# Relational graph layer with feed-forward block and top-two expert routing

A Trainium2 kernel in raw Bass, and a series of changes to it. Each change is traced through the code, then its result is given.

The kernel multiplies node features by a self weight and four relation weights on TensorE, stores the relation rows in DRAM, and gathers them per edge chunk through GPSIMD. VectorE builds one-hot selectors from the step tables and adds each step's TensorE product into `agg`, in rings of 12 steps. Norms and a GELU feed-forward block follow in a loop over pairs of node tiles, and then 35 expert slot tiles run in rings of `MR = 5` before the two results per node are combined. Each engine runs its own instruction stream, and explicit semaphores order them. PSUM is one `ps` tensor of eight banks of 512 fp32 columns, which the phases reuse.

## The inputs

The reference program's inputs, by name, type and shape:

~~~text
x: float32 [1250, 512]
src: int32 [20000]
dst: int32 [20000]
edge_type_4: int32 [20000]
edge_weight: float32 [20000]
L0_gnn_W_self: float32 [512, 512]
L0_gnn_b_self: float32 [512]
L0_gnn_W_rel: float32 [4, 512, 512]
L0_gnn_b_rel: float32 [4, 512]
L0_gnn_ln1_g: float32 [512]
L0_gnn_ln1_b: float32 [512]
L0_gnn_ln2_g: float32 [512]
L0_gnn_ln2_b: float32 [512]
L0_gnn_W_ffn1: float32 [512, 1024]
L0_gnn_b_ffn1: float32 [1024]
L0_gnn_W_ffn2: float32 [1024, 512]
L0_gnn_b_ffn2: float32 [512]
L0_ffn_router_w: float32 [16, 512]
L0_ffn_router_b: float32 [16]
L0_ffn_w1: float32 [16, 256, 512]
L0_ffn_b1: float32 [16, 256]
L0_ffn_w2: float32 [16, 512, 256]
L0_ffn_b2: float32 [16, 512]
~~~

## The kernel

This version passes the check below. Parts that the changes do not touch are left out, as marked.

~~~python
from contextlib import ExitStack
import concourse.bass as bass
from concourse import mybir
F32 = mybir.dt.float32
BF16 = mybir.dt.bfloat16
I32 = mybir.dt.int32
U32 = mybir.dt.uint32
ALU = mybir.AluOpType
ACT = mybir.ActivationFunctionType
AX = mybir.AxisListType
ds = bass.ds
P = 128
D = 512
KD = D // P
NODES = 1250
NT = -(-NODES // P)
NP = NT * P
EDGES = 20000
EC = -(-EDGES // P)
ECP = EC + 1
REL = 4
FF = 1024
KF = FF // P
EPS = 1e-5
GROUP = 4
RING = 3 * GROUP
FAST = -(-(EC + NT - 1) // RING)
ALL = -(-EC * NT // RING)
PAIRS = (ALL + 1) * RING
PIECE = PAIRS // 4
AW = D + 2
BLOCK_SHIFT = 7
EXPERTS = 16
EF = 256
KE = EF // P
SLOT_TILES = (2 * NP + EXPERTS * (P - 1)) // P
EW = KD * EF + KE * D + KE
MR = 5
assert SLOT_TILES % MR == 0 and PAIRS % 4 == 0 and NT % 2 == 0
V_SELF, V_REL, V_G1, V_B1, V_G2, V_B2, V_F2, NV = 0, 1, 5, 6, 7, 8, 9, 10
def several(nc, engine, table, most):
    _, values = nc.values_load_multi_w_load_instructions(
        table, engines=(engine,), min_val=0, max_val=most,
        skip_runtime_bounds_check_because="the table is worked out from sums that stay within the bounds")
    return values
class Turn:
    def __init__(self, eng, sem, first, step):
        self.eng, self.sem, self.step = eng, sem, step
        self.reg = eng.alloc_register()
        eng.reg_mov(self.reg, first)
    def wait(self):
        self.eng.wait_ge(self.sem, self.reg)
        self.eng.reg_add(self.reg, self.reg, self.step)
class Steps:
    def __init__(self, sem):
        self.sem, self.n, self.at, self.per = sem, 0, None, 0
    def loop(self, it, per):
        self.at, self.per, self.first = it, per, self.n
    def end(self, trips):
        assert self.n - self.first == self.per, (self.n - self.first, self.per)
        self.n = self.first + self.per * trips
        self.at = None
    def did(self, ins):
        ins.then_inc(self.sem, 1)
        self.n += 1
    def now(self):
        return self.n if self.at is None else self.at * self.per + self.n
def program(nc, x, src, dst, typ, wgt, w_self, w_rel, vecs, w1, w2, bf1, rwT, rb, experts, eb2, out):
    ctx = ExitStack()
    with ctx:
        def sb(name, shape, dt=F32):
            return ctx.enter_context(nc.sbuf_tensor(name, shape, dt))
        def sem(name):
            return ctx.enter_context(nc.semaphore(name))
        msg = nc.dram_tensor("msg", (REL * NP, D), F32, kind="Internal").ap()
        xslot = nc.dram_tensor("xslot", (SLOT_TILES * P, D), F32, kind="Internal").ap()
        yslot = nc.dram_tensor("yslot", (SLOT_TILES * P, D), F32, kind="Internal").ap()
# ... lines 78 to 98 left out
        lohi = sb("lohi", [P, 2, 2])
        npc = sb("npc", [P, 2])
        s_end = sb("s_end", [P, 2])
        s_beg = sb("s_beg", [P, 2])
        a_off = sb("a_off", [P, 2])
        npair = sb("npair", [1, 2], I32)
        steps = sb("steps", [33, PAIRS], I32)
        ctab = steps[0:1, :]
        btab = steps[32:33, :]
        st = sb("st", [P, NT, 6])
        mv = sb("mv", [P, NT, 2])
        var = sb("var", [P, NT])
        rs = sb("rs", [P, NT])
        mhalf = sb("mhalf", [P, NT])
        sm = sb("sm", [P, 2, 8])
# ... lines 114 to 118 left out
        ps = ctx.enter_context(nc.psum_tensor("ps", [P, 8 * D], F32))
        def flat(ap):
            return ap.rearrange("p a b -> p (a b)")
        def flat_rows(ap):
            return ap.rearrange("a p n -> (a p) n")
        def bank(i, a=0, n=D):
            return ps[:, i * D + a:i * D + a + n]
# ... lines 126 to 133 left out
        HB = PAIRS // 2
        def bfrow(i):
            return greg[:, i * HB:(i + 1) * HB].bitcast(BF16)
# ... lines 137 to 147 left out
        R = NT * EXPERTS
        xs = greg[:, 0:MR * D].rearrange("p (u n) -> p u n", u=MR)
        ys = greg[:, MR * D:2 * MR * D].rearrange("p (u n) -> p u n", u=MR)
        SCR = (0, 1, 2, 0, 1)
        xsT = treg[:, 0:3 * D].rearrange("p (s k n) -> p s k n", s=3, k=KD)
        ehT = treg[:, 3 * D:3 * D + 3 * EF].rearrange("p (s k n) -> p s k n", s=3, k=KE)
        yg = greg[:, 0:8 * D].rearrange("p (u c n) -> p u c n", u=4, c=2)
        rt = treg[:, 12 * D:15 * D]
        def rslot(i, n=R):
            return rt[:, i * R:i * R + n].rearrange("p (t e) -> p t e", e=EXPERTS) if n == R else rt[:, i * R:i * R + n]
        e1 = rslot(0)
        e2 = rslot(1)
        rank = rslot(2)
        prod = rslot(3)
# ... lines 162 to 205 left out
        s_sel = sem("one_hot_ready")
        s_mm = sem("step_product")
        s_sums = sem("sums_written")
        s_aggd = sem("aggregated")
        s_ffw = sem("ffn_weights_in")
        c_dve = sem("node_dve_step")
        c_var = sem("node_variance")
        c_rs = sem("node_one_over_sigma")
        c_pool = sem("node_pool_step")
        c_x1 = sem("x1_ready")
        c_x1T = sem("x1_transposed")
        c_x1Tc = sem("x1_transposed_in_sbuf")
        c_x1b = sem("x1_plus_bias")
# ... lines 219 to 247 left out
        e_yt = sem("expert_product_taken")
        e_out = [sem(f"slot_rows_out{u}") for u in range(MR)]
        f_g = [sem(f"results_gathered{u}") for u in range(4)]
        f_dve = sem("combine_step")
        f_done = sem("tile_combined")
        f_out = sem("out_written")
        msg_t = msg.rearrange("(r t p) d -> (r t) p d", r=REL, p=P)
        xslot_t = xslot.rearrange("(t p) d -> t p d", p=P)
        yslot_t = yslot.rearrange("(t p) d -> t p d", p=P)
        block = ctx.enter_context(nc.Block())
        @block.sync
        def _(sp):
            for a, b in ((dst_i, dst), (src_i, src), (typ_i, typ)):
                sp.dma_start(a[:, :], b).then_inc(s_edge, 16)
            sp.dma_start(w_e[:, :], wgt).then_inc(s_edge, 16)
            sp.dma_start(x_res[:, :, :], x.rearrange("(t p) d -> p t d", p=P)).then_inc(s_x, 16)
            sp.dma_start(ws_v, w_self.rearrange("(k p) n -> p k n", p=P)).then_inc(s_wself, 16)
            sp.wait_ge(s_wself, 16)
            for r in range(REL):
                sp.dma_start(wr_v[:, r * KD * D:(r + 1) * KD * D].rearrange("p (k n) -> p k n", k=KD),
                             w_rel[r].rearrange("(k p) n -> p k n", p=P)).then_inc(s_wrel, 16)
                sp.wait_ge(s_wrel, 16 * (r + 1))
            with sp.Fori(0, REL) as r:
                for t in range(NT):
                    sp.wait_ge(s_evac, r * NT + (NT + t + 1))
                    sp.dma_start(msg_t[ds(r * NT + t, 1), :, :].rearrange("a p d -> (a p) d"),
                                 stage[:, t % 5, :]).then_inc(s_tab[t % 5], 16)
            sp.wait_ge(s_prod, NT * (REL + 1))
            sp.dma_start(w1_v, w1.rearrange("(k p) n -> p k n", p=P)).then_inc(s_ffw, 16)
            sp.dma_start(w2_v, w2.rearrange("(k p) n -> p k n", p=P)).then_inc(s_ffw, 16)
            sp.wait_ge(c_f, NT)
            sp.wait_ge(d_tab, 1)
            def load_w(t, u):
                e = sp.value_load(texp[0:1, ds(t, 1)], min_val=0, max_val=EXPERTS - 1)
                sp.dma_start(ew_v[:, u, :], flat_rows(experts[ds(e, 1), :, :])).then_inc(e_w[u], 16)
            def load_x(t, u):
                sp.dma_start(xs[:, u, :], flat_rows(xslot_t[ds(t, 1), :, :])).then_inc(e_x[u], 16)
            def store(t, u):
                sp.wait_ge(e_yt, t + 1)
                sp.dma_start(flat_rows(yslot_t[ds(t, 1), :, :]), ys[:, u, :]).then_inc(e_out[u], 16)
            for u in range(MR):
                load_w(u, u)
            sp.wait_ge(d_sc, 16 * 2 * NT)
            for u in range(MR):
                load_x(u, u)
            with sp.Fori(0, SLOT_TILES // MR - 1) as it:
                for u in range(MR):
                    store(it * MR + u, u)
                    load_w(it * MR + (u + MR), u)
                    load_x(it * MR + (u + MR), u)
            for u in range(MR):
                store(SLOT_TILES - MR + u, u)
            for t in range(NT):
                sp.wait_ge(f_done, t + 1)
                sp.dma_start(out.rearrange("(t p) d -> t p d", p=P)[t], x_res[:, t, :]).then_inc(f_out, 16)
            sp.wait_ge(f_out, 16 * NT)
        @block.gpsimd
        def _(pool):
# ... lines 306 to 348 left out
            def gathers(it0, it1):
                with pool.Fori(it0, it1) as it:
                    for g in range(3):
                        for u in range(g * GROUP, (g + 1) * GROUP):
                            nc.gpsimd.indirect_dma_start(
                                gath[:, u, :], None, msg,
                                bass.IndirectOffsetOnAxis(ap=row_i[:, u:u + 1], axis=0)).then_inc(s_gath[u], 16)
                        next_group.wait()
            gathers(0, FAST)
            n = pool.value_load(npair[0:1, 0:1], min_val=1, max_val=EC * NT)
# ... lines 359 to 361 left out
            def power(s):
                pool.wait_ge(c_var, cp.now() + 1)
                cp.n += 1
                nc.gpsimd.tensor_tensor(sm[:, s, 3:4], sm[:, s, 2:3], mhalf[:, 0:1], ALU.pow).then_inc(c_rs, 1)
            x1_there = Turn(pool, c_x1, 1, 1)
            def first_norm(it):
                for s in range(2):
                    power(s)
                for s in range(2):
                    x1_there.wait()
                    t = it * 2 + s
                    nc.gpsimd.tensor_tensor(flat(work[:, ds(t, 1), :]), x1[:, s, :], vec[:, V_F2, :],
                                            ALU.add).then_inc(c_x1b, 1)
            def other_norms():
                for _ in range(2):
                    for s in range(2):
                        power(s)
# ... lines 379 to 387 left out
            pool.wait_ge(d_pos, 1)
            pool.wait_ge(s_zero, 16)
            for t in range(NT):
                for c in range(2):
# ... lines 392 to 394 left out
            for u in range(MR):
                pool.wait_ge(e_out[u], 16 * SLOT_TILES // MR)
            for t in range(NT):
                if t >= 4:
                    pool.wait_ge(f_done, t - 3)
                for c in range(2):
                    nc.gpsimd.indirect_dma_start(
                        yg[:, t % 4, c, :], None, yslot,
                        bass.IndirectOffsetOnAxis(ap=pos_i[:, 2 * t + c:2 * t + c + 1], axis=0)).then_inc(f_g[t % 4], 16)
        @block.scalar
        def _(act):
            act.dma_start(vec[:, :, :], vecs.rearrange("v d -> (v d)").partition_broadcast(P)
                          .rearrange("p (v d) -> p v d", v=NV)).then_inc(s_vec, 16)
            act.dma_start(bf1_s[:, :], bf1).then_inc(s_ffw, 16)
            act.dma_start(rw_s[:, :, :], rwT.rearrange("(k p) e -> p k e", p=P)).then_inc(s_ffw, 16)
            act.dma_start(rb_s[:, :], rb.partition_broadcast(P)).then_inc(s_ffw, 16)
            act.dma_start(eb2_s[:, :], eb2).then_inc(s_ffw, 16)
            for t in range(NT):
                act.wait_ge(s_xnT, t + 1)
                nc.scalar.copy(xT[:, t, :, :].rearrange("p k n -> p (k n)"), bank(5 + t % 3)).then_inc(s_xTc, 1)
            act.wait_ge(s_sums, GROUP)
            act.dma_start(xslot.rearrange("(t p) d -> p t d", p=P),
                          agg[:, 0:D].unsqueeze(1).to_broadcast([P, SLOT_TILES, D])).then_inc(s_zero, 16)
            for q in range(8):
                act.wait_ge(s_tabp, q + 1)
                tab, p0 = (ctab, 0) if q < 4 else (btab, 32)
                nc.scalar.copy(tab[:, (q % 4) * PIECE:(q % 4 + 1) * PIECE],
                               ps[p0:p0 + 1, (5 + q % 2) * D:(5 + q % 2) * D + PIECE])\
                    .then_inc(s_tabc, 1)
            act.wait_ge(s_tabc, 8)
            act.wait_ge(s_etab, 3)
            def lay_out(c, u):
                nc.scalar.copy(dw[:, u, :], dstw[:, ds(c, 1), :].rearrange("p a b -> p (a b)"))
                return nc.scalar.copy(row_i[:, u:u + 1], erow[:, ds(c, 1)])
            def chunks_from(i):
                return several(nc, mybir.EngineType.Activation, ctab[:, ds(i, RING)], EC)
            cs = chunks_from(0)
            for g in range(3):
                for u in range(GROUP):
                    last = lay_out(cs[g * GROUP + u], g * GROUP + u)
                last.then_inc(s_idx, 1)
            group_added = Turn(act, s_sums, 2 * GROUP, GROUP)
            def indices(it0, it1):
                with act.Fori(it0, it1) as it:
                    cs = chunks_from((it + 1) * RING)
                    for g in range(3):
                        group_added.wait()
                        for u in range(GROUP):
                            last = lay_out(cs[g * GROUP + u], g * GROUP + u)
                        last.then_inc(s_idx, 1)
            indices(0, FAST)
            n = act.value_load(npair[0:1, 0:1], min_val=1, max_val=EC * NT)
            with act.If(n > FAST * RING):
                indices(FAST, ALL)
            act.wait_ge(s_ffw, 16 * 6)
            act.wait_ge(s_aggd, 1)
            def copy_x1T(it):
                for s in range(2):
                    act.wait_ge(c_x1T, it * 2 + (s + 1))
                    nc.scalar.copy(x1T[:, :, s, :], bank(s).rearrange("p (k n) -> p k n", k=KD)).then_inc(c_x1Tc, 1)
            def hidden(it):
                if not isinstance(it, int) or it > 0:
                    act.wait_ge(c_f, it * 2)
                for f in range(KF):
                    act.wait_ge(c_h, it * KF + (f + 1))
                    nc.scalar.activation(hT[:, f, :], bank(4 + f % 4, 0, 2 * P), ACT.Gelu,
                                         bias=bf1_s[:, f:f + 1]).then_inc(c_g, 1)
            def copy_xmT(it):
                for s in range(2):
                    act.wait_ge(c_xmT, it * 2 + (s + 1))
                    nc.scalar.copy(xmT[:, s, :, :].rearrange("p k n -> p (k n)"), bank(4 + s)).then_inc(c_xmTc, 1)
            logits_there = Turn(act, c_lg, 1, 1)
            def copy_logits(it):
                for s in range(2):
                    logits_there.wait()
                    nc.scalar.copy(flat(lg[:, ds(it * 2 + s, 1), :]), bank(6 + s, 0, EXPERTS)).then_inc(c_lgt, 1)
            copy_x1T(0)
            hidden(0)
# ... lines 473 to 479 left out
            for it in (NT // 2 - 2, NT // 2 - 1):
                copy_xmT(it)
                copy_logits(it)
            act.wait_ge(d_lg0, 1)
            nc.scalar.activation(lg[:, :, :], lg[:, :, :], ACT.Exp).then_inc(d_ex, 1)
            for t in range(NT):
                act.wait_ge(d_gT, t + 1)
                nc.scalar.copy(gT[:, t, :], ps[0:EXPERTS, (2 + t % 2) * D:(2 + t % 2) * D + P]).then_inc(d_gTc, 1)
            def expert(t, u):
                m = SCR[u]
                act.wait_ge(e_xT, t + 1)
                nc.scalar.copy(xsT[:, m, :, :].rearrange("p k n -> p (k n)"), bank(m)).then_inc(e_xTc, 1)
                act.wait_ge(e_h, t + 1)
                for f in range(KE):
                    nc.scalar.activation(ehT[:, m, f, :], bank(6 + u % 2, f * P, P), ACT.Gelu,
                                         bias=ew_v[:, u, EW - KE + f:EW - KE + f + 1]).then_inc(e_g, 1)
            with act.Fori(0, SLOT_TILES // MR) as it:
                for u in range(MR):
                    expert(it * MR + u, u)
        @block.tensor
        def _(pe):
            pe.wait_ge(s_cst, 7)
            pe.wait_ge(s_blk, 1)
            nc.tensor.transpose(bank(7, 0, P), blk_f[:, 0:P], ident[:, :])
            nc.tensor.transpose(ps[0:EC - P, 7 * D + P:7 * D + 2 * P], blk_f[:, P:EC], ident[:, :]).then_inc(s_blkT, 1)
            pe.wait_ge(s_npc, 2)
            rest = EC - P
            nc.tensor.matmul(bank(7, 256, 1), tri_incl[:, :], npc[:, 0:1], start=True, stop=True)
            nc.tensor.matmul(ps[0:rest, 7 * D + 257:7 * D + 258], ones[:, 0:rest], npc[:, 0:1], start=True, stop=False)
            nc.tensor.matmul(ps[0:rest, 7 * D + 257:7 * D + 258], tri_incl[0:rest, 0:rest], npc[0:rest, 1:2],
                             start=False, stop=True)
            nc.tensor.matmul(bank(7, 258, 1), ones[:, :], npc[:, 0:1], start=True, stop=False)
            nc.tensor.matmul(bank(7, 258, 1), ones[0:rest, :], npc[0:rest, 1:2], start=False, stop=True)\
                .then_inc(s_pre, 1)
            for t in range(NT):
                pe.wait_ge(s_xn, t + 1)
                if t == 2:
                    pe.wait_ge(s_off, 1)
                if t >= 3:
                    pe.wait_ge(s_xTc, t - 2)
                for k in range(KD):
                    tr = nc.tensor.transpose(bank(5 + t % 3, k * P, P), work[:, t, k * P:(k + 1) * P], ident[:, :])
                tr.then_inc(s_xnT, 1)
            pe.wait_ge(s_wself, 16)
            for t in range(NT):
                pe.wait_ge(s_xTc, t + 1)
                if t >= 5:
                    pe.wait_ge(s_evac, t - 4)
                for k in range(KD):
                    mm = nc.tensor.matmul(bank(t % 5), xT[:, t, k, :], ws_v[:, k, :], start=(k == 0), stop=(k == KD - 1))
                mm.then_inc(s_prod, 1)
            pe.wait_ge(s_mask, 2)
            for q in range(8):
                if q >= 2:
                    pe.wait_ge(s_tabc, q - 1)
                m = le_end if q < 4 else in_blk
                p0 = 0 if q < 4 else 32
                o = ps[p0:p0 + 1, (5 + q % 2) * D:(5 + q % 2) * D + PIECE]
                c = slice((q % 4) * PIECE, (q % 4 + 1) * PIECE)
                nc.tensor.matmul(o, ones_bf[:, 0:1], m[0][:, c], start=True, stop=False)
                nc.tensor.matmul(o, ones_bf[0:rest, 0:1], m[1][0:rest, c], start=False, stop=True).then_inc(s_tabp, 1)
            with pe.Fori(0, REL) as r:
                pe.wait_ge(s_wrel, r * 16 + 16)
                for t in range(NT):
                    pe.wait_ge(s_evac, r * NT + (NT + t - 4))
                    for k in range(KD):
                        mm = nc.tensor.matmul(bank(t % 5), xT[:, t, k, :], wr_v[:, ds(r * (KD * D) + k * D, D)],
                                              start=(k == 0), stop=(k == KD - 1))
                    mm.then_inc(s_prod, 1)
            pe.wait_ge(s_evac, NT * (REL + 1))
            pe.wait_ge(s_tabc, 8)
            def sums(it0, it1):
                with pe.Fori(it0, it1) as it:
                    for u in range(RING):
                        pe.wait_ge(s_gath[u], it * 16 + 16)
                        pe.wait_ge(s_sel, it * RING + (u + 1))
                        pe.wait_ge(s_sums, it * RING + (u + 1))
                        b = 2 * (u % GROUP)
                        nc.tensor.matmul(bank(b), sel[:, u, :], gath[:, u, :], start=True, stop=True)
                        nc.tensor.matmul(bank(b + 1, 0, 1), sel[:, u, :], ones[:, 0:1], start=True, stop=True)\
                            .then_inc(s_mm, 1)
# ... lines 561 to 566 left out
            def turn_x1(it):
                for s in range(2):
                    pe.wait_ge(c_x1, it * 2 + (s + 1))
                    for k in range(KD):
                        tr = nc.tensor.transpose(bank(s, k * P, P), x1[:, s, k * P:(k + 1) * P], ident[:, :])
                    tr.then_inc(c_x1T, 1)
            def ffn(it, first=False):
                for f in range(KF):
                    if f == 0:
# ... lines 576 to 578 left out
                    for k in range(KD):
                        mm = nc.tensor.matmul(bank(4 + f % 4, 0, 2 * P), w1_v[:, k, f * P:(f + 1) * P],
                                              x1T[:, k, :, :].rearrange("p s n -> p (s n)"),
                                              start=(k == 0), stop=(k == KD - 1))
                    mm.then_inc(c_h, 1)
                for s in range(2):
                    if not first:
                        pe.wait_ge(c_ft, it * 2 + (s - 1))
                    for f in range(KF):
                        if s == 0:
                            pe.wait_ge(c_g, it * KF + (f + 1))
                        mm = nc.tensor.matmul(bank(2 + s), hT[:, f, s * P:(s + 1) * P], w2_v[:, f, :],
                                              start=(f == 0), stop=(f == KF - 1))
                    mm.then_inc(c_f, 1)
            def turn_xm(it):
                for s in range(2):
                    pe.wait_ge(c_xm, it * 2 + (s + 1))
                    for k in range(KD):
                        tr = nc.tensor.transpose(bank(4 + s, k * P, P), xm[:, s, k * P:(k + 1) * P], ident[:, :])
                    tr.then_inc(c_xmT, 1)
            def logits(it):
                for s in range(2):
                    pe.wait_ge(c_xmTc, it * 2 + (s + 1))
                    for k in range(KD):
                        mm = nc.tensor.matmul(bank(6 + s, 0, EXPERTS), xmT[:, s, k, :], rw_s[:, k, :],
                                              start=(k == 0), stop=(k == KD - 1))
                    mm.then_inc(c_lg, 1)
                pe.wait_ge(c_lgt, it * 2 + 2)
            turn_x1(0)
# ... lines 608 to 619 left out
            nc.tensor.matmul(bank(0, 0, R), tri_bf[:, :], oh_bf, start=True, stop=True)
            nc.tensor.matmul(bank(1, 0, R), ones_bf[:, :], oh_bf, start=True, stop=True).then_inc(d_cnt, 1)
            pe.wait_ge(d_gall, 1)
            for t in range(NT):
# ... lines 624 to 627 left out
            for t in range(NT):
                pe.wait_ge(d_gTc, t + 1)
                if t >= 4:
                    pe.wait_ge(d_b2t, t - 3)
                nc.tensor.matmul(bank(4 + t % 4), gT[:, t, :], eb2_s[:, :], start=True, stop=True).then_inc(d_b2, 1)
            pe.wait_ge(d_b2t, NT)
            def ahead(sem_, val):
                if not isinstance(val, int) or val > 0:
                    pe.wait_ge(sem_, val)
            def first_product(t, u, nth):
                m = SCR[u]
                pe.wait_ge(e_x[u], nth)
                ahead(e_xTc, t - 1)
                for k in range(KD):
                    tr = nc.tensor.transpose(bank(m, k * P, P), xs[:, u, k * P:(k + 1) * P], ident[:, :])
                tr.then_inc(e_xT, 1)
                pe.wait_ge(e_w[u], nth)
                pe.wait_ge(e_xTc, t + 1)
                ahead(e_g, t * KE)
                for f in range(KE):
                    for k in range(KD):
                        mm = nc.tensor.matmul(bank(6 + u % 2, f * P, P),
                                              ew_v[:, u, k * EF + f * P:k * EF + (f + 1) * P], xsT[:, m, k, :],
                                              start=(k == 0), stop=(k == KD - 1))
                mm.then_inc(e_h, 1)
            def second_product(t, u):
                m = SCR[u]
                pe.wait_ge(e_g, t * KE + KE)
                ahead(e_yt, t - 1)
                for f in range(KE):
                    mm = nc.tensor.matmul(bank(3 + m), ehT[:, m, f, :],
                                          ew_v[:, u, KD * EF + f * D:KD * EF + (f + 1) * D],
                                          start=(f == 0), stop=(f == KE - 1))
                mm.then_inc(e_y, 1)
            def expert_tiles(it, last=False):
                for u in range(MR):
                    if u < MR - 1:
                        first_product(it * MR + (u + 1), u + 1, it * 16 + 16)
                    elif not last:
                        first_product(it * MR + (u + 1), 0, it * 16 + 32)
                    second_product(it * MR + u, u)
# ... lines 669 to 674 left out
        def _(dve):
            v = nc.vector
            own = Steps(s_dve)
            def sync(steps):
                dve.wait_ge(steps.sem, steps.now())
            dve.wait_ge(s_edge, 64)
            own.did(v.tensor_scalar(blk_i[:, :], dst_i[:, :], BLOCK_SHIFT, None, ALU.logical_shift_right))
            own.did(v.tensor_scalar(erow[:, :], typ_i[:, :], float(NP), None, ALU.mult))
            sync(own)
            v.tensor_copy(blk_f[:, :], blk_i[:, :]).then_inc(s_blk, 1)
            v.tensor_copy(dstw[:, :, 0], dst_i[:, :]).then_inc(s_etab, 1)
            v.tensor_copy(dstw[:, :, 1], w_e[:, :]).then_inc(s_etab, 1)
            v.tensor_tensor(erow[:, :], erow[:, :], src_i[:, :], ALU.add).then_inc(s_etab, 1)
            dve.wait_ge(s_blkT, 1)
            for h, n in ((0, P), (1, EC - P)):
# ... lines 690 to 693 left out
            for h, n in ((0, P), (1, EC - P)):
                v.scalar_tensor_tensor(out=npc[0:n, h:h + 1], in0=lohi[0:n, h, 1:2], scalar=1.0,
                                       in1=lohi[0:n, h, 0:1], op0=ALU.add, op1=ALU.subtract).then_inc(s_npc, 1)
            dve.wait_ge(s_x, 16)
            for t in range(NT):
                own.did(v.bn_stats(st[:, t, :], x_res[:, t, :]))
# ... lines 700 to 704 left out
            dve.wait_ge(s_pre, 1)
            dve.wait_ge(s_npc, 2)
            for h, n in ((0, P), (1, EC - P)):
                own.did(v.tensor_copy(s_end[0:n, h:h + 1], ps[0:n, 7 * D + 256 + h:7 * D + 257 + h]))
# ... lines 709 to 722 left out
            for t in range(NT):
                dve.wait_ge(s_sb, t + 1)
                dve.wait_ge(s_prod, t + 1)
                v.tensor_tensor(work[:, t, :], work[:, t, :], bank(t % 5), ALU.add).then_inc(s_evac, 1)
            with dve.Fori(0, REL) as r:
                for t in range(NT):
                    dve.wait_ge(s_prod, r * NT + (NT + t + 1))
                    if t >= 5:
                        dve.wait_ge(s_tab[t - 5], r * 32 + 16)
                    v.tensor_tensor(stage[:, t % 5, :], bank(t % 5), flat(vec[:, ds(r + V_REL, 1), :]),
                                    ALU.add).then_inc(s_evac, 1)
                for u in range(5):
                    dve.wait_ge(s_tab[u], r * 32 + 32)
            dve.wait_ge(s_tabc, 8)
            dve.wait_ge(s_zero, 16)
            dve.wait_ge(s_cst, 1)
            def tiles_of(first, n):
                return several(nc, mybir.EngineType.DVE, btab[:, ds(first, n)], NT - 1)
            def one_hot(bs, g, nth):
                dve.wait_ge(s_idx, nth)
                for u in range(GROUP):
                    i = g * GROUP + u
                    v.tensor_scalar(sel[:, i, :], num[:, ds(bs[u] * P, P)], dw[:, i, 0:1], dw[:, i, 1:2],
                                    ALU.is_equal, ALU.mult).then_inc(s_sel, 1)
            def add(bs, it, g):
                for u in range(GROUP):
                    i = g * GROUP + u
                    dve.wait_ge(s_mm, it * RING + (i + 1))
                    dve.wait_ge(s_sums, it * RING + (i + GROUP))
                    sums = agg[:, ds(bs[u] * AW, D + 1)]
                    v.tensor_tensor(sums, sums, ps[:, 2 * u * D:2 * u * D + D + 1], ALU.add).then_inc(s_sums, 1)
            one_hot(tiles_of(0, GROUP), 0, 1)
            def aggregate(it0, it1):
                with dve.Fori(it0, it1) as it:
                    tiles = tiles_of(it * RING, RING + GROUP)
                    for g in range(3):
                        one_hot(tiles[(g + 1) * GROUP:(g + 2) * GROUP], (g + 1) % 3, it * 3 + (g + 2))
                        add(tiles[g * GROUP:(g + 1) * GROUP], it, g)
            aggregate(0, FAST)
            n = dve.value_load(npair[0:1, 0:1], min_val=1, max_val=EC * NT)
            with dve.If(n > FAST * RING):
                aggregate(FAST, ALL)
            v.tensor_copy(sm[:, 0, 0:1], ones[:, 0:1]).then_inc(s_aggd, 1)
            dve.wait_ge(s_aggd, 1)
            cs = Steps(c_dve)
            rsn = Steps(c_rs)
            def stats(t, s):
                cs.did(v.bn_stats(st[:, s, :], t))
            def norm_stats(srcs):
                for s in range(2):
                    cs.did(v.bn_stats(st[:, s, :], srcs[s]))
                sync(cs)
                cs.did(v.memset(sm[:, 0, 4:5], 0.0))
                for s in range(2):
                    cs.did(v.bn_aggr(mv[:, s, :], st[:, s, :]))
                sync(cs)
                for s in range(2):
                    v.tensor_scalar(sm[:, s, 2:3], mv[:, s, 1:2], EPS, None, ALU.add).then_inc(c_var, 1)
            def scaled(srcs, gain):
                for s in range(2):
                    cs.did(v.scalar_tensor_tensor(out=tmp[:, s, :], in0=srcs[s], scalar=mv[:, s, 0:1],
                                                  in1=vec[:, gain, :], op0=ALU.subtract, op1=ALU.mult))
                sync(cs)
                rsn.n += 2
                sync(rsn)
            def first_norm(it):
                for s in range(2):
                    t = it * 2 + s
                    cs.did(v.tensor_scalar(sm[:, s, 0:1], agg[:, ds(t * AW + D, 1)], 1.0, None, ALU.max))
                sync(cs)
                for s in range(2):
                    cs.did(v.reciprocal(sm[:, s, 1:2], sm[:, s, 0:1]))
                sync(cs)
                for s in range(2):
                    t = it * 2 + s
                    cs.did(v.scalar_tensor_tensor(out=h1[:, s, :], in0=agg[:, ds(t * AW, D)], scalar=sm[:, s, 1:2],
                                                  in1=flat(work[:, ds(t, 1), :]), op0=ALU.mult, op1=ALU.add))
                sync(cs)
                norm_stats([h1[:, s, :] for s in range(2)])
                scaled([h1[:, s, :] for s in range(2)], V_G1)
                for s in range(2):
                    if not isinstance(it, int) or it > 0:
                        dve.wait_ge(c_x1T, it * 2 + (s - 1))
                        dve.wait_ge(c_x1b, it * 2 + (s - 1))
                    v.scalar_tensor_tensor(out=x1[:, s, :], in0=tmp[:, s, :], scalar=sm[:, s, 3:4],
                                           in1=vec[:, V_B1, :], op0=ALU.mult, op1=ALU.add).then_inc(c_x1, 1)
                dve.wait_ge(c_x1, it * 2 + 2)
            def other_norms(it):
                for s in range(2):
                    dve.wait_ge(c_f, it * 2 + (s + 1))
                    dve.wait_ge(c_x1b, it * 2 + (s + 1))
                    v.tensor_tensor(y1[:, s, :], flat(work[:, ds(it * 2 + s, 1), :]), bank(2 + s),
                                    ALU.add).then_inc(c_ft, 1)
                dve.wait_ge(c_ft, it * 2 + 2)
                ys_ = [y1[:, s, :] for s in range(2)]
                norm_stats(ys_)
                scaled(ys_, V_G2)
                for s in range(2):
                    cs.did(v.scalar_tensor_tensor(out=y1[:, s, :], in0=tmp[:, s, :], scalar=sm[:, s, 3:4],
                                                  in1=vec[:, V_B2, :], op0=ALU.mult, op1=ALU.add))
                sync(cs)
                for s in range(2):
                    cs.did(v.tensor_tensor(y1[:, s, :], y1[:, s, :], flat(x_res[:, ds(it * 2 + s, 1), :]), ALU.add))
                sync(cs)
                norm_stats(ys_)
                for s in range(2):
                    cs.did(v.tensor_scalar(flat(x_res[:, ds(it * 2 + s, 1), :]), y1[:, s, :], 1.0, None, ALU.mult))
                rsn.n += 2
                sync(rsn)
                for s in range(2):
                    v.tensor_scalar(xm[:, s, :], y1[:, s, :], mv[:, s, 0:1], sm[:, s, 3:4],
                                    ALU.subtract, ALU.mult).then_inc(c_xm, 1)
                for s in range(2):
                    cs.did(v.tensor_scalar(flat(work[:, ds(it * 2 + s, 1), :]), y1[:, s, :], mv[:, s, 0:1],
                                           sm[:, s, 3:4], ALU.subtract, ALU.mult))
                sync(cs)
            first_norm(0)
            first_norm(1)
            with dve.Fori(0, NT // 2 - 2) as it:
                cs.loop(it, 33)
                rsn.loop(it, 6)
                other_norms(it)
                first_norm(it + 2)
                dve.wait_ge(c_xmT, it * 2 + 2)
            cs.end(NT // 2 - 2)
            rsn.end(NT // 2 - 2)
# ... lines 849 to 852 left out
            def did(ins):
                rd.did(ins)
                sync(rd)
# ... lines 856 to 886 left out
            did(v.tensor_scalar(cnt_i[:, :], cnt_i[:, :], BLOCK_SHIFT, None, ALU.logical_shift_right))
            did(v.tensor_copy(row16[:, 0, :], cnt_i[:, :]))
            did(v.tensor_tensor_scan(row16[:, 1, :], ones[:, 0:EXPERTS], row16[:, 0, :], 0.0, ALU.mult, ALU.add))
            tab = [1, SLOT_TILES + 1, EXPERTS]
            did(v.tensor_tensor(tcmp[:, :, :], num[0:1, 0:SLOT_TILES + 1].unsqueeze(2).to_broadcast(tab),
                                row16[0:1, 1:2, :].to_broadcast(tab), ALU.is_ge))
            did(v.tensor_reduce(texp_f[:, :], tcmp[:, :, :], AX.X, ALU.add))
            v.tensor_scalar(texp[:, :], texp_f[:, :], float(EXPERTS - 1), None, ALU.min).then_inc(d_tab, 1)
            did(v.tensor_tensor(row16[:, 2, :], row16[:, 1, :], row16[:, 0, :], ALU.subtract))
            rd.did(v.tensor_scalar(row16[:, 3, :], row16[:, 2, :], float(P), None, ALU.mult))
            did(v.tensor_tensor(rank, cum[:, 0:NT, :], bank(0, 0, R).rearrange("p (t e) -> p t e", e=EXPERTS), ALU.add))
            did(v.tensor_tensor(rank, rank, row16[:, 3:4, :].to_broadcast(per_t), ALU.add))
            for c, e in ((0, e1), (1, e2)):
# ... lines 900 to 902 left out
            for t in range(NT):
                dve.wait_ge(d_b2, t + 1)
                v.tensor_tensor(x_res[:, t, :], x_res[:, t, :], bank(4 + t % 4), ALU.add).then_inc(d_b2t, 1)
            def take(t, u):
                dve.wait_ge(e_y, t + 1)
                v.tensor_copy(ys[:, u, :], bank(3 + SCR[u])).then_inc(e_yt, 1)
            for u in range(MR):
                take(u, u)
            with dve.Fori(1, SLOT_TILES // MR) as it:
                for u in range(MR):
                    dve.wait_ge(e_out[u], it * 16)
                    take(it * MR + u, u)
            dve.wait_ge(d_b2t, NT)
            for t in range(NT):
                dve.wait_ge(f_g[t % 4], 32 * (t // 4 + 1))
                v.scalar_tensor_tensor(out=x_res[:, t, :], in0=yg[:, t % 4, 0, :], scalar=m8[:, t, 0:1],
                                       in1=x_res[:, t, :], op0=ALU.mult, op1=ALU.add).then_inc(f_dve, 1)
                dve.wait_ge(f_dve, t + 1)
                v.scalar_tensor_tensor(out=x_res[:, t, :], in0=yg[:, t % 4, 1, :], scalar=m8[:, t, 1:2],
                                       in1=x_res[:, t, :], op0=ALU.mult, op1=ALU.add).then_inc(f_done, 1)
def kernel(**inputs):
# ... lines 924 to 927 left out
    def chunks(v, fill):
        full = np.full((ECP * P,), fill, v.dtype)
        full[0:EDGES] = v
        return np.ascontiguousarray(full.reshape(ECP, P).T)
# ... lines 932 to 948 left out
    args = [nc.dram_tensor(n, v.shape, mybir.dt.from_np(v.dtype), kind="ExternalInput").ap() for n, v in arrays.items()]
    out = nc.dram_tensor("out", (NP, D), F32, kind="ExternalOutput").ap()
# ... lines 951 to 954 left out
~~~

## The check

Each version is built for the chip and then run in the instruction-level simulator with its race detector on. The run must end, and the outputs must be finite and agree with the reference within bounds. A version can fail by a data race (a PSUM bank conflict among them), a semaphore race, a deadlock, NaN or inf, wrong values, a read of memory that it has not written, or a refusal by the build. The simulator fills memory that was never written with NaN and refuses most reads of bytes that still belong to an earlier tile.

## Change 1, to the kernel above

~~~diff
--- before.py
+++ after.py
@@ -3,6 +3,7 @@
 from concourse import mybir
 F32 = mybir.dt.float32
 BF16 = mybir.dt.bfloat16
+I16 = mybir.dt.int16
 I32 = mybir.dt.int32
 U32 = mybir.dt.uint32
 ALU = mybir.AluOpType
@@ -38,11 +39,6 @@
 MR = 5
 assert SLOT_TILES % MR == 0 and PAIRS % 4 == 0 and NT % 2 == 0
 V_SELF, V_REL, V_G1, V_B1, V_G2, V_B2, V_F2, NV = 0, 1, 5, 6, 7, 8, 9, 10
-def several(nc, engine, table, most):
-    _, values = nc.values_load_multi_w_load_instructions(
-        table, engines=(engine,), min_val=0, max_val=most,
-        skip_runtime_bounds_check_because="the table is worked out from sums that stay within the bounds")
-    return values
 class Turn:
     def __init__(self, eng, sem, first, step):
         self.eng, self.sem, self.step = eng, sem, step
@@ -102,9 +98,8 @@
         s_beg = sb("s_beg", [P, 2])
         a_off = sb("a_off", [P, 2])
         npair = sb("npair", [1, 2], I32)
-        steps = sb("steps", [33, PAIRS], I32)
-        ctab = steps[0:1, :]
-        btab = steps[32:33, :]
+        ctab = sb("ctab", [1, PAIRS], I16)
+        btab = sb("btab", [1, PAIRS], I16)
         st = sb("st", [P, NT, 6])
         mv = sb("mv", [P, NT, 2])
         var = sb("var", [P, NT])
@@ -209,6 +204,7 @@
         s_aggd = sem("aggregated")
         s_ffw = sem("ffn_weights_in")
         c_dve = sem("node_dve_step")
+        c_st = sem("node_stats")
         c_var = sem("node_variance")
         c_rs = sem("node_one_over_sigma")
         c_pool = sem("node_pool_step")
@@ -417,30 +413,29 @@
                           agg[:, 0:D].unsqueeze(1).to_broadcast([P, SLOT_TILES, D])).then_inc(s_zero, 16)
             for q in range(8):
                 act.wait_ge(s_tabp, q + 1)
-                tab, p0 = (ctab, 0) if q < 4 else (btab, 32)
-                nc.scalar.copy(tab[:, (q % 4) * PIECE:(q % 4 + 1) * PIECE],
-                               ps[p0:p0 + 1, (5 + q % 2) * D:(5 + q % 2) * D + PIECE])\
+                tab = ctab if q < 4 else btab
+                nc.scalar.copy(tab[0:1, (q % 4) * PIECE:(q % 4 + 1) * PIECE], ps[0:1, (5 + q % 2) * D:(5 + q % 2) * D + PIECE])\
                     .then_inc(s_tabc, 1)
             act.wait_ge(s_tabc, 8)
-            act.wait_ge(s_etab, 3)
+            act.wait_ge(s_etab, 1)
             def lay_out(c, u):
                 nc.scalar.copy(dw[:, u, :], dstw[:, ds(c, 1), :].rearrange("p a b -> p (a b)"))
                 return nc.scalar.copy(row_i[:, u:u + 1], erow[:, ds(c, 1)])
-            def chunks_from(i):
-                return several(nc, mybir.EngineType.Activation, ctab[:, ds(i, RING)], EC)
-            cs = chunks_from(0)
+            def chunk(i):
+                return act.value_load(ctab[0:1, ds(i, 1)], min_val=0, max_val=EC)
             for g in range(3):
+                cs = [chunk(g * GROUP + u) for u in range(GROUP)]
                 for u in range(GROUP):
-                    last = lay_out(cs[g * GROUP + u], g * GROUP + u)
+                    last = lay_out(cs[u], g * GROUP + u)
                 last.then_inc(s_idx, 1)
             group_added = Turn(act, s_sums, 2 * GROUP, GROUP)
             def indices(it0, it1):
                 with act.Fori(it0, it1) as it:
-                    cs = chunks_from((it + 1) * RING)
                     for g in range(3):
+                        cs = [chunk((it + 1) * RING + (g * GROUP + u)) for u in range(GROUP)]
                         group_added.wait()
                         for u in range(GROUP):
-                            last = lay_out(cs[g * GROUP + u], g * GROUP + u)
+                            last = lay_out(cs[u], g * GROUP + u)
                         last.then_inc(s_idx, 1)
             indices(0, FAST)
             n = act.value_load(npair[0:1, 0:1], min_val=1, max_val=EC * NT)
@@ -533,8 +528,7 @@
                 if q >= 2:
                     pe.wait_ge(s_tabc, q - 1)
                 m = le_end if q < 4 else in_blk
-                p0 = 0 if q < 4 else 32
-                o = ps[p0:p0 + 1, (5 + q % 2) * D:(5 + q % 2) * D + PIECE]
+                o = ps[0:1, (5 + q % 2) * D:(5 + q % 2) * D + PIECE]
                 c = slice((q % 4) * PIECE, (q % 4 + 1) * PIECE)
                 nc.tensor.matmul(o, ones_bf[:, 0:1], m[0][:, c], start=True, stop=False)
                 nc.tensor.matmul(o, ones_bf[0:rest, 0:1], m[1][0:rest, c], start=False, stop=True).then_inc(s_tabp, 1)
@@ -736,8 +730,8 @@
             dve.wait_ge(s_tabc, 8)
             dve.wait_ge(s_zero, 16)
             dve.wait_ge(s_cst, 1)
-            def tiles_of(first, n):
-                return several(nc, mybir.EngineType.DVE, btab[:, ds(first, n)], NT - 1)
+            def tiles_of(first):
+                return [dve.value_load(btab[0:1, ds(first + u, 1)], min_val=0, max_val=NT - 1) for u in range(GROUP)]
             def one_hot(bs, g, nth):
                 dve.wait_ge(s_idx, nth)
                 for u in range(GROUP):
@@ -751,13 +745,15 @@
                     dve.wait_ge(s_sums, it * RING + (i + GROUP))
                     sums = agg[:, ds(bs[u] * AW, D + 1)]
                     v.tensor_tensor(sums, sums, ps[:, 2 * u * D:2 * u * D + D + 1], ALU.add).then_inc(s_sums, 1)
-            one_hot(tiles_of(0, GROUP), 0, 1)
+            one_hot(tiles_of(0), 0, 1)
             def aggregate(it0, it1):
                 with dve.Fori(it0, it1) as it:
-                    tiles = tiles_of(it * RING, RING + GROUP)
+                    now = tiles_of(it * RING)
                     for g in range(3):
-                        one_hot(tiles[(g + 1) * GROUP:(g + 2) * GROUP], (g + 1) % 3, it * 3 + (g + 2))
-                        add(tiles[g * GROUP:(g + 1) * GROUP], it, g)
+                        ahead = tiles_of(it * RING + (g + 1) * GROUP)
+                        one_hot(ahead, (g + 1) % 3, it * 3 + (g + 2))
+                        add(now, it, g)
+                        now = ahead
             aggregate(0, FAST)
             n = dve.value_load(npair[0:1, 0:1], min_val=1, max_val=EC * NT)
             with dve.If(n > FAST * RING):
~~~

This change makes `ctab` and `btab` separate int16 tables on partition 0, reads their entries with single `value_load` calls group by group, and lowers ScalarE's wait on `s_etab` from 3 to 1. Two things are to be checked: whether `dstw` and `erow` are fully written before `lay_out` reads them, and whether `now` in `aggregate` always names the tiles for which `sel` was built.

VectorE raises `s_etab` three times, in this order: `dstw[:, :, 0]`, `dstw[:, :, 1]`, the add into `erow`. The lowered wait names only the first. `lay_out` also stands behind `act.wait_ge(s_tabc, 8)`, whose copies wait for `s_tabp`. TensorE raises `s_tabp` below `pe.wait_ge(s_npc, 2)`, and VectorE's two `npc` writes follow its `erow` add in VectorE's strict FIFO. All three writes therefore precede `lay_out`.

`one_hot(tiles_of(0), 0, 1)` fills slots 0 to 3 from `btab` entries 0 to 3. In pass `it`, `now` starts at entries `it*12` to `it*12+3`. Each `g` builds `sel` for `ahead`, four entries on, adds `now`, then sets `now = ahead`. At `g = 2`, `ahead` is `it*12+12` to `it*12+15` in slots 0 to 3, the entries that the next pass rereads. The highest index is 130*12+15 = 1575, below `PAIRS` = 1584. `add` names the tiles whose selectors were built.

Verdict: it passes the check.

Result: the version passed the check.

## Change 2, to the kernel above

~~~diff
--- before.py
+++ after.py
@@ -36,6 +36,9 @@
 SLOT_TILES = (2 * NP + EXPERTS * (P - 1)) // P
 EW = KD * EF + KE * D + KE
 MR = 5
+USUAL = -(-2 * NP // P) + EXPERTS // 2
+LOOPED = USUAL // MR
+FREE = 5
 assert SLOT_TILES % MR == 0 and PAIRS % 4 == 0 and NT % 2 == 0
 V_SELF, V_REL, V_G1, V_B1, V_G2, V_B2, V_F2, NV = 0, 1, 5, 6, 7, 8, 9, 10
 def several(nc, engine, table, most):
@@ -251,6 +254,8 @@
         f_dve = sem("combine_step")
         f_done = sem("tile_combined")
         f_out = sem("out_written")
+        def tiles_used(eng):
+            return eng.value_load(npair[0:1, 1:2], min_val=1, max_val=SLOT_TILES)
         msg_t = msg.rearrange("(r t p) d -> (r t) p d", r=REL, p=P)
         xslot_t = xslot.rearrange("(t p) d -> t p d", p=P)
         yslot_t = yslot.rearrange("(t p) d -> t p d", p=P)
@@ -403,6 +408,9 @@
                         bass.IndirectOffsetOnAxis(ap=pos_i[:, 2 * t + c:2 * t + c + 1], axis=0)).then_inc(f_g[t % 4], 16)
         @block.scalar
         def _(act):
+            for a, b in ((dst_i, dst), (src_i, src), (typ_i, typ), (w_e, wgt)):
+                act.dma_start(a[:, :], b).then_inc(s_edge, 16)
+            act.wait_ge(s_x, 16)
             act.dma_start(vec[:, :, :], vecs.rearrange("v d -> (v d)").partition_broadcast(P)
                           .rearrange("p (v d) -> p v d", v=NV)).then_inc(s_vec, 16)
             act.dma_start(bf1_s[:, :], bf1).then_inc(s_ffw, 16)
@@ -415,6 +423,8 @@
             act.wait_ge(s_sums, GROUP)
             act.dma_start(xslot.rearrange("(t p) d -> p t d", p=P),
                           agg[:, 0:D].unsqueeze(1).to_broadcast([P, SLOT_TILES, D])).then_inc(s_zero, 16)
+            act.dma_start(yslot[USUAL * P:, :].rearrange("(t p) d -> p t d", p=P),
+                          agg[:, 0:D].unsqueeze(1).to_broadcast([P, SLOT_TILES - USUAL, D])).then_inc(s_zero, 16)
             for q in range(8):
                 act.wait_ge(s_tabp, q + 1)
                 tab, p0 = (ctab, 0) if q < 4 else (btab, 32)
@@ -493,9 +503,14 @@
                 for f in range(KE):
                     nc.scalar.activation(ehT[:, m, f, :], bank(6 + u % 2, f * P, P), ACT.Gelu,
                                          bias=ew_v[:, u, EW - KE + f:EW - KE + f + 1]).then_inc(e_g, 1)
-            with act.Fori(0, SLOT_TILES // MR) as it:
+            with act.Fori(0, LOOPED) as it:
                 for u in range(MR):
                     expert(it * MR + u, u)
+            for t in range(LOOPED * MR, USUAL):
+                expert(t, t % MR)
+            with act.If(tiles_used(act) > USUAL):
+                for t in range(USUAL, SLOT_TILES):
+                    expert(t, t % MR)
         @block.tensor
         def _(pe):
             pe.wait_ge(s_cst, 7)
@@ -520,14 +535,15 @@
                 for k in range(KD):
                     tr = nc.tensor.transpose(bank(5 + t % 3, k * P, P), work[:, t, k * P:(k + 1) * P], ident[:, :])
                 tr.then_inc(s_xnT, 1)
-            pe.wait_ge(s_wself, 16)
-            for t in range(NT):
-                pe.wait_ge(s_xTc, t + 1)
-                if t >= 5:
-                    pe.wait_ge(s_evac, t - 4)
-                for k in range(KD):
-                    mm = nc.tensor.matmul(bank(t % 5), xT[:, t, k, :], ws_v[:, k, :], start=(k == 0), stop=(k == KD - 1))
-                mm.then_inc(s_prod, 1)
+            pe.wait_ge(s_xTc, NT)
+            with pe.Fori(0, REL) as r:
+                pe.wait_ge(s_wrel, r * 16 + 16)
+                for t in range(NT):
+                    pe.wait_ge(s_evac, r * NT + (t + 1))
+                    for k in range(KD):
+                        mm = nc.tensor.matmul(bank(t % 5), xT[:, t, k, :], wr_v[:, ds(r * (KD * D) + k * D, D)],
+                                              start=(k == 0), stop=(k == KD - 1))
+                    mm.then_inc(s_prod, 1)
             pe.wait_ge(s_mask, 2)
             for q in range(8):
                 if q >= 2:
@@ -538,15 +554,13 @@
                 c = slice((q % 4) * PIECE, (q % 4 + 1) * PIECE)
                 nc.tensor.matmul(o, ones_bf[:, 0:1], m[0][:, c], start=True, stop=False)
                 nc.tensor.matmul(o, ones_bf[0:rest, 0:1], m[1][0:rest, c], start=False, stop=True).then_inc(s_tabp, 1)
-            with pe.Fori(0, REL) as r:
-                pe.wait_ge(s_wrel, r * 16 + 16)
-                for t in range(NT):
-                    pe.wait_ge(s_evac, r * NT + (NT + t - 4))
-                    for k in range(KD):
-                        mm = nc.tensor.matmul(bank(t % 5), xT[:, t, k, :], wr_v[:, ds(r * (KD * D) + k * D, D)],
-                                              start=(k == 0), stop=(k == KD - 1))
-                    mm.then_inc(s_prod, 1)
-            pe.wait_ge(s_evac, NT * (REL + 1))
+            pe.wait_ge(s_wself, 16)
+            for t in range(NT):
+                pe.wait_ge(s_evac, REL * NT + t + 1)
+                for k in range(KD):
+                    mm = nc.tensor.matmul(bank(t % 5), xT[:, t, k, :], ws_v[:, k, :], start=(k == 0), stop=(k == KD - 1))
+                mm.then_inc(s_prod, 1)
+            pe.wait_ge(s_evac, NT * (REL + 1) + FREE)
             pe.wait_ge(s_tabc, 8)
             def sums(it0, it1):
                 with pe.Fori(it0, it1) as it:
@@ -890,6 +904,7 @@
             tab = [1, SLOT_TILES + 1, EXPERTS]
             did(v.tensor_tensor(tcmp[:, :, :], num[0:1, 0:SLOT_TILES + 1].unsqueeze(2).to_broadcast(tab),
                                 row16[0:1, 1:2, :].to_broadcast(tab), ALU.is_ge))
+            rd.did(v.tensor_copy(npair[0:1, 1:2], row16[0:1, 1, EXPERTS - 1:EXPERTS]))
             did(v.tensor_reduce(texp_f[:, :], tcmp[:, :, :], AX.X, ALU.add))
             v.tensor_scalar(texp[:, :], texp_f[:, :], float(EXPERTS - 1), None, ALU.min).then_inc(d_tab, 1)
             did(v.tensor_tensor(row16[:, 2, :], row16[:, 1, :], row16[:, 0, :], ALU.subtract))
@@ -908,10 +923,17 @@
                 v.tensor_copy(ys[:, u, :], bank(3 + SCR[u])).then_inc(e_yt, 1)
             for u in range(MR):
                 take(u, u)
-            with dve.Fori(1, SLOT_TILES // MR) as it:
+            with dve.Fori(1, LOOPED) as it:
                 for u in range(MR):
                     dve.wait_ge(e_out[u], it * 16)
                     take(it * MR + u, u)
+            def take_rest(first, end):
+                for t in range(first, end):
+                    dve.wait_ge(e_out[t % MR], t // MR * 16)
+                    take(t, t % MR)
+            take_rest(LOOPED * MR, USUAL)
+            with dve.If(tiles_used(dve) > USUAL):
+                take_rest(USUAL, SLOT_TILES)
             dve.wait_ge(d_b2t, NT)
             for t in range(NT):
                 dve.wait_ge(f_g[t % 4], 32 * (t // 4 + 1))
~~~

This change runs the relation products before the self products, adds edge loads on the ScalarE queue, and splits the expert tiles at `USUAL`. Two things are to be checked: whether every count of `s_evac` that TensorE waits for can be reached in the new order, and whether `s_edge` at 64 means that all edge buffers have landed and no transfer still writes them.

The first wait on `s_evac` is `pe.wait_ge(s_evac, r * NT + (t + 1))` with `r` and `t` at 0: count 1 before the first product. VectorE's printed increments of `s_evac` each follow a wait for `s_prod` of at least 1, and the products behind TensorE's wait raise `s_prod`. That is a circle. The last wait asks for 50 + 5 = 55, while the printed increments sum to 10 + 4*10 = 50. This fault is not met first: TensorE must pass `pe.wait_ge(s_xTc, NT)`, which needs ten ScalarE copies, and ScalarE issues its new loads before any copy.

SP loads `dst_i`, `src_i`, `typ_i` and `w_e`, 4*16 = 64 on `s_edge`. ScalarE loads the same four at the head of its stream, another 64, with no wait before them. The Trainium skill's page "DMA: Bandwidth & Descriptors" leaves only a waited completion to order two transfers. Both queues therefore write `dst_i` unordered, a data race. The bytes agree, but 64 of 128 can be reached while `typ_i` has not landed and VectorE reads it.

Verdict: it fails with a data race.

Result: the version failed with a data race.

~~~text
RaceCondition: Single-core race (core 0)
WRITE(dst_i) without proper synchronization with prior op WRITE(dst_i) that updates edges_in to 16, but this WRITE only waited on edges_in >= 0. Both are SDMA packets (numbered per (queue, engine) ring, over the whole run, in the order their producers registered them): prior is packets on HWDGE queue of SP (qSPDynamicHW) engines 0,1,2,3,4,5,6,7,8,9,10,11,12,13,14,15 (#0 on engine 0); current is packets on HWDGE queue of Activation (qActDynamicHW) engines 0,1,2,3,4,5,6,7,8,9,10,11,12,13,14,15 (#0 on engine 0): different DMA queues, and nothing but a waited semaphore orders packets across queues [cut]
[cut]
~~~

## Change 3, on top of change 1

~~~diff
--- before.py
+++ after.py
@@ -147,6 +147,8 @@
         xsT = treg[:, 0:3 * D].rearrange("p (s k n) -> p s k n", s=3, k=KD)
         ehT = treg[:, 3 * D:3 * D + 3 * EF].rearrange("p (s k n) -> p s k n", s=3, k=KE)
         yg = greg[:, 0:8 * D].rearrange("p (u c n) -> p u c n", u=4, c=2)
+        def hcol(m):
+            return 6 * D + m * EF
         rt = treg[:, 12 * D:15 * D]
         def rslot(i, n=R):
             return rt[:, i * R:i * R + n].rearrange("p (t e) -> p t e", e=EXPERTS) if n == R else rt[:, i * R:i * R + n]
@@ -204,7 +206,6 @@
         s_aggd = sem("aggregated")
         s_ffw = sem("ffn_weights_in")
         c_dve = sem("node_dve_step")
-        c_st = sem("node_stats")
         c_var = sem("node_variance")
         c_rs = sem("node_one_over_sigma")
         c_pool = sem("node_pool_step")
@@ -417,7 +418,7 @@
                 nc.scalar.copy(tab[0:1, (q % 4) * PIECE:(q % 4 + 1) * PIECE], ps[0:1, (5 + q % 2) * D:(5 + q % 2) * D + PIECE])\
                     .then_inc(s_tabc, 1)
             act.wait_ge(s_tabc, 8)
-            act.wait_ge(s_etab, 1)
+            act.wait_ge(s_etab, 3)
             def lay_out(c, u):
                 nc.scalar.copy(dw[:, u, :], dstw[:, ds(c, 1), :].rearrange("p a b -> p (a b)"))
                 return nc.scalar.copy(row_i[:, u:u + 1], erow[:, ds(c, 1)])
@@ -484,9 +485,9 @@
                 m = SCR[u]
                 act.wait_ge(e_xT, t + 1)
                 nc.scalar.copy(xsT[:, m, :, :].rearrange("p k n -> p (k n)"), bank(m)).then_inc(e_xTc, 1)
-                act.wait_ge(e_h, t + 1)
                 for f in range(KE):
-                    nc.scalar.activation(ehT[:, m, f, :], bank(6 + u % 2, f * P, P), ACT.Gelu,
+                    act.wait_ge(e_h, t * KE + (f + 1))
+                    nc.scalar.activation(ehT[:, m, f, :], ps[:, hcol(m) + f * P:hcol(m) + (f + 1) * P], ACT.Gelu,
                                          bias=ew_v[:, u, EW - KE + f:EW - KE + f + 1]).then_inc(e_g, 1)
             with act.Fori(0, SLOT_TILES // MR) as it:
                 for u in range(MR):
@@ -632,18 +633,18 @@
                 m = SCR[u]
                 pe.wait_ge(e_x[u], nth)
                 ahead(e_xTc, t - 1)
+                ahead(e_g, (t - 1) * KE)
                 for k in range(KD):
                     tr = nc.tensor.transpose(bank(m, k * P, P), xs[:, u, k * P:(k + 1) * P], ident[:, :])
                 tr.then_inc(e_xT, 1)
                 pe.wait_ge(e_w[u], nth)
                 pe.wait_ge(e_xTc, t + 1)
-                ahead(e_g, t * KE)
                 for f in range(KE):
                     for k in range(KD):
-                        mm = nc.tensor.matmul(bank(6 + u % 2, f * P, P),
+                        mm = nc.tensor.matmul(ps[:, hcol(m) + f * P:hcol(m) + (f + 1) * P],
                                               ew_v[:, u, k * EF + f * P:k * EF + (f + 1) * P], xsT[:, m, k, :],
                                               start=(k == 0), stop=(k == KD - 1))
-                mm.then_inc(e_h, 1)
+                    mm.then_inc(e_h, 1)
             def second_product(t, u):
                 m = SCR[u]
                 pe.wait_ge(e_g, t * KE + KE)
~~~

This change places the expert hidden products at `hcol(m)` in PSUM, signals `e_h` once per half, and replaces the wait on `e_g` with an earlier, looser one. Two things are to be checked: whether ScalarE has finished with whatever PSUM at `hcol(m)` TensorE's next products touch, and whether each `e_h` count awaited in `expert` stands for the half it reads.

`hcol(m)` is 3072, 3328 and 3584 for `m` = 0, 1, 2, so slots 0 and 1 share bank 6. Before tile t's products, `ahead(e_g, (t - 1) * KE)` covers the gelus through tile t-2. For tile t-1 there is `pe.wait_ge(e_xTc, t + 1)`: ScalarE's copy of tile t stands behind both gelus of tile t-1 in its strict FIFO. TensorE's next tile therefore finds ScalarE finished with the region.

`mm.then_inc(e_h, 1)` now sits inside the `f` loop, so half f of tile t raises `e_h` to 2t+f+1, the count that `expert` awaits. The number stands for the right half. At tile 0, however, count 1 releases the gelu on columns 3072 to 3199 while TensorE goes straight on to the four matmuls of `f = 1`, into columns 3200 to 3327. No wait separates them, and both ranges lie in bank 6 on all 128 partitions. The Trainium skill's page "PSUM — Partial Sum Buffer" makes two engines in one bank and quadrant a collision even at disjoint columns. The read races with the write, and on the chip its data can be wrong.

Verdict: it fails with a data race.

Result: the version failed with a data race.

~~~text
PsumBankConflict: PSUM bank conflict (core 0): Activation READ(ps) and the earlier PE WRITE(ps) both use PSUM bank 6, partitions 0-31, and nothing orders them: the earlier instruction is PE instruction #993 and engine Activation is only synchronized with PE instructions through #989. Two engines may not access one 2048-byte PSUM bank within the same 32-partition quadrant at the same time, reads included and whether or not their bytes overlap (here partitions 0-127 on PE and 0-127 on Activation): the bank is one single-ported RAM per partition and the hardware does not arbitrate. On trn2 the NEFF runs to completion and NRT reports TRAINIUM_NC_ERROR_TYPE_PSUM_COLLISION (NRT_EXEC_COMPLETED_WITH_ERR, code 1004), a colliding read can return corrupted data and a colliding Activation or DVE write is mostly dropped; measured for every pairing of a PE write, an Activation read or write and a DVE read or write in one block, clean across quadrants and across banks. Order the two with a semaphore wait, or put them on different banks. (neuron-cc's scheduler fences such pairs, in a pass concourse does not run; Tile serializes the accesses to each PSUM bank.)
[cut]
~~~

## Change 4, on top of change 1

~~~diff
--- before.py
+++ after.py
@@ -147,6 +147,8 @@
         xsT = treg[:, 0:3 * D].rearrange("p (s k n) -> p s k n", s=3, k=KD)
         ehT = treg[:, 3 * D:3 * D + 3 * EF].rearrange("p (s k n) -> p s k n", s=3, k=KE)
         yg = greg[:, 0:8 * D].rearrange("p (u c n) -> p u c n", u=4, c=2)
+        def hcol(m):
+            return 6 * D + m * EF
         rt = treg[:, 12 * D:15 * D]
         def rslot(i, n=R):
             return rt[:, i * R:i * R + n].rearrange("p (t e) -> p t e", e=EXPERTS) if n == R else rt[:, i * R:i * R + n]
@@ -484,9 +486,9 @@
                 m = SCR[u]
                 act.wait_ge(e_xT, t + 1)
                 nc.scalar.copy(xsT[:, m, :, :].rearrange("p k n -> p (k n)"), bank(m)).then_inc(e_xTc, 1)
-                act.wait_ge(e_h, t + 1)
                 for f in range(KE):
-                    nc.scalar.activation(ehT[:, m, f, :], bank(6 + u % 2, f * P, P), ACT.Gelu,
+                    act.wait_ge(e_h, t * KE + (f + 1))
+                    nc.scalar.activation(ehT[:, m, f, :], ps[:, hcol(m) + f * P:hcol(m) + (f + 1) * P], ACT.Gelu,
                                          bias=ew_v[:, u, EW - KE + f:EW - KE + f + 1]).then_inc(e_g, 1)
             with act.Fori(0, SLOT_TILES // MR) as it:
                 for u in range(MR):
@@ -497,7 +499,7 @@
             pe.wait_ge(s_blk, 1)
             nc.tensor.transpose(bank(7, 0, P), blk_f[:, 0:P], ident[:, :])
             nc.tensor.transpose(ps[0:EC - P, 7 * D + P:7 * D + 2 * P], blk_f[:, P:EC], ident[:, :]).then_inc(s_blkT, 1)
-            pe.wait_ge(s_npc, 2)
+            pe.wait_ge(s_npc, 1)
             rest = EC - P
             nc.tensor.matmul(bank(7, 256, 1), tri_incl[:, :], npc[:, 0:1], start=True, stop=True)
             nc.tensor.matmul(ps[0:rest, 7 * D + 257:7 * D + 258], ones[:, 0:rest], npc[:, 0:1], start=True, stop=False)
@@ -632,6 +634,7 @@
                 m = SCR[u]
                 pe.wait_ge(e_x[u], nth)
                 ahead(e_xTc, t - 1)
+                ahead(e_g, (t - 1) * KE)
                 for k in range(KD):
                     tr = nc.tensor.transpose(bank(m, k * P, P), xs[:, u, k * P:(k + 1) * P], ident[:, :])
                 tr.then_inc(e_xT, 1)
@@ -764,11 +767,11 @@
             rsn = Steps(c_rs)
             def stats(t, s):
                 cs.did(v.bn_stats(st[:, s, :], t))
+            stats_there = Turn(dve, c_st, 2, 2)
             def norm_stats(srcs):
                 for s in range(2):
-                    cs.did(v.bn_stats(st[:, s, :], srcs[s]))
-                sync(cs)
-                cs.did(v.memset(sm[:, 0, 4:5], 0.0))
+                    v.bn_stats(st[:, s, :], srcs[s]).then_inc(c_st, 1)
+                stats_there.wait()
                 for s in range(2):
                     cs.did(v.bn_aggr(mv[:, s, :], st[:, s, :]))
                 sync(cs)
@@ -835,7 +838,7 @@
             first_norm(0)
             first_norm(1)
             with dve.Fori(0, NT // 2 - 2) as it:
-                cs.loop(it, 33)
+                cs.loop(it, 24)
                 rsn.loop(it, 6)
                 other_norms(it)
                 first_norm(it + 2)
~~~

This change makes `expert` read `hcol(m)` on per-half counts of `e_h`, lowers TensorE's wait on `s_npc` to 1, and counts the `bn_stats` steps on `c_st`. Two things are to be checked: whether `first_product` fills the columns and raises the `e_h` counts that `expert` expects, and whether both columns of `npc` are written before the matmuls read them.

`first_product` keeps `mm.then_inc(e_h, 1)` outside its `f` loop, one count per tile, and still writes `bank(6 + u % 2, f * P, P)`. `expert` awaits `t * KE + (f + 1)`. For tile 0 the second half needs 2, which only tile 1's products give. Those wait for `e_xTc` at 2, and the copy that raises it follows the stuck gelu. For `u = 1` the columns differ too: written from 3584, read from `hcol(1)` = 3328. These faults lie in the expert phase, after aggregation and the feed-forward block.

The prefix sums come near the start of TensorE's stream, so their fault is met first. VectorE writes `npc[0:128, 0:1]` and raises `s_npc` to 1, then writes `npc[0:29, 1:2]` and raises it to 2. TensorE now waits for 1. Its third matmul below that wait takes `npc[0:rest, 1:2]` as operand, with `rest` = 29 and no further wait between. Count 1 vouches for column 0 only, so VectorE's second write may still be pending when TensorE reads column 1. That is a data race on `npc`.

Verdict: it fails with a data race.

Result: the version failed with a data race.

~~~text
RaceCondition: Single-core race (core 0)
READ(npc) without proper synchronization with prior op WRITE(npc) which is DVE instruction #12, but this READ is only synchronized with DVE instructions through #11.
Prior Instruction I-3361 : DVE TensorScalarPtr out=[dt.float32@npc_set+1:[[2, 29], [1, 1]]] in=[dt.float32@lohi_set+3:[[4, 29], [1, 1]], 1, dt.float32@lohi_set+2:[[4, 29], [1, 1]]] op0=AluOpType.add reverse0=False op1=AluOpType.subtract reverse1=False apply_transpose=False is_tensor_scalar_addr=False is_scalar_tensor_tensor=True is_tensor_tensor_scan=False negate_second_output=False  update:S[pairs_per_chunk]++1
[cut]
~~~

## Change 5, on top of change 1

This one passes the check and is taken as given; later changes start from it.

~~~diff
--- before.py
+++ after.py
@@ -204,7 +204,6 @@
         s_aggd = sem("aggregated")
         s_ffw = sem("ffn_weights_in")
         c_dve = sem("node_dve_step")
-        c_st = sem("node_stats")
         c_var = sem("node_variance")
         c_rs = sem("node_one_over_sigma")
         c_pool = sem("node_pool_step")
@@ -417,7 +416,7 @@
                 nc.scalar.copy(tab[0:1, (q % 4) * PIECE:(q % 4 + 1) * PIECE], ps[0:1, (5 + q % 2) * D:(5 + q % 2) * D + PIECE])\
                     .then_inc(s_tabc, 1)
             act.wait_ge(s_tabc, 8)
-            act.wait_ge(s_etab, 1)
+            act.wait_ge(s_etab, 3)
             def lay_out(c, u):
                 nc.scalar.copy(dw[:, u, :], dstw[:, ds(c, 1), :].rearrange("p a b -> p (a b)"))
                 return nc.scalar.copy(row_i[:, u:u + 1], erow[:, ds(c, 1)])
~~~

## Change 6, on top of change 5

~~~diff
--- before.py
+++ after.py
@@ -147,6 +147,8 @@
         xsT = treg[:, 0:3 * D].rearrange("p (s k n) -> p s k n", s=3, k=KD)
         ehT = treg[:, 3 * D:3 * D + 3 * EF].rearrange("p (s k n) -> p s k n", s=3, k=KE)
         yg = greg[:, 0:8 * D].rearrange("p (u c n) -> p u c n", u=4, c=2)
+        def hcol(m):
+            return 6 * D + m * EF
         rt = treg[:, 12 * D:15 * D]
         def rslot(i, n=R):
             return rt[:, i * R:i * R + n].rearrange("p (t e) -> p t e", e=EXPERTS) if n == R else rt[:, i * R:i * R + n]
@@ -483,9 +485,9 @@
                 m = SCR[u]
                 act.wait_ge(e_xT, t + 1)
                 nc.scalar.copy(xsT[:, m, :, :].rearrange("p k n -> p (k n)"), bank(m)).then_inc(e_xTc, 1)
-                act.wait_ge(e_h, t + 1)
                 for f in range(KE):
-                    nc.scalar.activation(ehT[:, m, f, :], bank(6 + u % 2, f * P, P), ACT.Gelu,
+                    act.wait_ge(e_h, t * KE + (f + 1))
+                    nc.scalar.activation(ehT[:, m, f, :], ps[:, hcol(m) + f * P:hcol(m) + (f + 1) * P], ACT.Gelu,
                                          bias=ew_v[:, u, EW - KE + f:EW - KE + f + 1]).then_inc(e_g, 1)
             with act.Fori(0, SLOT_TILES // MR) as it:
                 for u in range(MR):
@@ -631,6 +633,7 @@
                 m = SCR[u]
                 pe.wait_ge(e_x[u], nth)
                 ahead(e_xTc, t - 1)
+                ahead(e_g, (t - 1) * KE)
                 for k in range(KD):
                     tr = nc.tensor.transpose(bank(m, k * P, P), xs[:, u, k * P:(k + 1) * P], ident[:, :])
                 tr.then_inc(e_xT, 1)
~~~

This change makes `expert` read the hidden products at `hcol(m)` after a wait on `e_h` for each half, and adds a wait on `e_g` before the transposes in `first_product`. Two things are to be checked: whether `first_product` raises `e_h` as often as `expert` waits for, and whether the PSUM columns that `expert` reads are those that `first_product` writes.

In `first_product` the line `mm.then_inc(e_h, 1)` stays after the `f` loop, so `e_h` rises once per tile, to 35 over all `SLOT_TILES`. `expert` now awaits `t * KE + (f + 1)`, which climbs to 70. At tile 0 ScalarE copies `xsT`, raising `e_xTc` to 1, passes count 1 and issues the gelu for `f = 0`. For `f = 1` it needs `e_h` at 2.

That second increment belongs to tile 1. There TensorE's new `ahead` call is given (1 - 1)*2 = 0 for `e_g` and adds no wait, and the transposes raise `e_xT` to 2. Then `pe.wait_ge(e_xTc, t + 1)` needs 2. ScalarE's second copy lies in `expert` for tile 1, behind the gelu it cannot issue. ScalarE waits for TensorE at `e_h`, and TensorE waits for ScalarE at `e_xTc`: a deadlock.

The columns are a second fault. Tile 0 is written and read from 3072, but `u = 1` is written in bank 7 from 3584 and read from `hcol(1)` = 3328. Tile 0 stops the engines before that read.

Verdict: it deadlocks.

Result: the version deadlocked.

~~~text
DeadlockException: Deadlock detected!
simulate(): machine quiescent with 11 timeline(s) still parked — deadlock:
  Core 0: PE waits for ACT, ACT waits for PE.
  The program has branches, so an instruction said to be still to come may never run.
  Core 0: PE is stuck at I-2992 (EventSemaphore, just before kernel.py:645): slot_rows_T_in_sbuf (Sem190) is 1 and must be >= 2. ACT I-2041 (TensorCopy, kernel.py:487) adds 1 on each pass of its loop, and ACT is stuck in that loop at I-2051; 4 more instructions would add to it.
  Core 0: ACT is stuck at I-2051 (Activation, kernel.py:490): expert_hidden_product (Sem191) is 1 and must be >= 2. PE I-3000 (Matmult, kernel.py:645) would add 1, but comes 8 instructions after I-2992, where PE is stuck; 13 more instructions would add to it.
[cut]
~~~
